# A change to a kernel

A Trainium2 kernel in raw Bass. Each change is traced through the code before it is run; then its result is given, and at the end why.

## The inputs

From the reference program:

~~~python
kernel_name = 'mk_flamingo_gated_d1_seqx_r8_40e133'
~~~

The reference program's inputs, by name, type and shape:

~~~text
x: float32 [32, 128, 128]
ctx_1024: float32 [32, 128, 128]
g_xattn: float32 [1]
g_ffn: float32 [1]
L0_xattn_Wq_w: float32 [128, 128]
L0_xattn_Wq_b: float32 [128]
L0_xattn_Wk_w: float32 [128, 128]
L0_xattn_Wk_b: float32 [128]
L0_xattn_Wv_w: float32 [128, 128]
L0_xattn_Wv_b: float32 [128]
L0_xattn_Wo_w: float32 [128, 128]
L0_xattn_Wo_b: float32 [128]
L0_ffn_norm_scale: float32 [128]
L0_ffn_w_router: float32 [8, 128]
L0_ffn_w_up: float32 [8, 704, 128]
L0_ffn_w_down: float32 [8, 128, 352]
~~~

## The kernel

This version passes the check below. Parts that the changes do not touch are left out, as marked.

~~~python
import concourse.bass as bass
import numpy as np
from concourse import mybir
from contextlib import ExitStack
F32 = mybir.dt.float32
BF16 = mybir.dt.bfloat16
U32 = mybir.dt.uint32
I32 = mybir.dt.int32
ALU = mybir.AluOpType
ACT = mybir.ActivationFunctionType
AX = mybir.AxisListType
B, S, D = 32, 128, 128
NH, DK = 16, 8
NI = NH // 2
E, H = 8, 352
CH = 4
NCH = B // CH
CT = CH * S
# ... lines 19 to 21 left out
NMAX = 2
ROWS = DK * SLOT - NMAX
STACKED = 16 * 2 * len(COMBO_Q)
HC = -(-H // 128)
EW = 2 * H + HC * D
CAP = B * S + 128
# ... lines 28 to 41 stand in the diff
def apart(eng, sem):
    eng.sem_inc(sem, 1)
class Chain:
    def __init__(self, eng, sem, base):
        self.eng, self.sem, self.base, self.n = eng, sem, base, 0
    def link(self, ins):
        self.n += 1
        ins.then_inc(self.sem, 1)
        self.eng.wait_ge(self.sem, self.base + self.n)
def flamingo(nc, x, ctx_in, gates, consts, wqk, bqk, wv, bvb, wo, bob, nscale, wr, wup, wdn, tokrow, out):
    ctx = ExitStack()
    with ctx:
        def sb(name, shape, dt=F32):
            return ctx.enter_context(nc.sbuf_tensor(name, shape, dt))
# ... lines 56 to 69 stand in the diff
        bqk_sb = sb("bqk_sb", [128, 2])
        wv_sb = sb("wv_sb", [128, 128])
        wo_sb, bo_sb, bop = sb("wo_sb", [128, 128]), sb("bo_sb", [3, 128]), sb("bop", [3, 2, 128])
        bhigh, bop3 = sb("bhigh", [3, 3, 128], BF16), sb("bop3", [3, 128], BF16)
        bv3 = sb("bv3", [128, 3])
        warm = sb("warm", [128, 512], BF16)
# ... lines 76 to 78 left out
        tok_sb = sb("tok_sb", [128, B, 2], U32)
        tg, silu_table = sb("tg", [128, 2]), sb("silu_table", [128, 1])
        mhalf = sb("mhalf", [128, 2, CH])
        x_sb = sb("x_sb", [128, B, D])
        ctx_sb = sb("ctx_sb", [128, 2, CH, D])
        xh = sb("xh", [128, CH, D])
        xTs, cTs = sb("xTs", [128, CT]), sb("cTs", [128, CT])
        qa, qb, ka, kb = (sb(n, [128, CT]) for n in ("qa", "qb", "ka", "kb"))
        r1 = sb("r1", [128, 2, CT])
        parts = sb("parts", [128, 2, 3, CT], BF16)
        qs = sb("qs", [128, 2, NI, CT], BF16)
        ks = sb("ks", [128, 2, NI, CT], BF16)
        v9 = sb("v9", [128, 2, CH, NH, DK + 1])
        nmx = sb("nmx", [128, 2, NH])
        mTs = sb("mTs", [NH, 2, NMAX, S], BF16)
        pt = sb("pt", [128, NH, S])
        oT = sb("oT", [128, NH // 4, S])
        rc = sb("rc", [128, NH])
        on, onT = sb("on", [128, D]), sb("onT", [128, D])
# ... lines 98 to 102 left out
        fscale, fbias = sb("fscale", [128, B]), sb("fbias", [128, B])
        xr = sb("xr", [128, 2, CH, 2, RW])
        nTs = sb("nTs", [128, CT])
# ... lines 106 to 111 left out
        cs = sb("cs", [128, E])
        tp, tm = sb("tp", [128, CH, E]), sb("tm", [128, 2, CH, E])
        slf = sb("slf", [128, 2, CH])
        slu = sb("slu", [128, 2, CH, 2], U32)
        sume, rsum = sb("sume", [128, CH]), sb("rsum", [128, CH])
        wf_sb = sb("wf_sb", [128, E * EW])
# ... lines 118 to 124 stand in the diff
        w4, w3 = sb("w4", [1, NT // 4]), sb("w3", [1, NT // 4])
        padrow = sb("padrow", [1, E], I32)
        pad_sb = sb("pad_sb", [128, RW])
        xs = sb("xs", [128, R, RW])
        xT = sb("xT", [128, 2, 128])
        sg, hh = sb("sg", [128, 2, H]), sb("hh", [128, 2, H])
# ... lines 131 to 137 stand in the diff
        heads_ps = HB[:, :].rearrange("p (h d) -> p h d", h=NH)
        mT_ps = SMALL[0:NH, 256:384]
        NW0, NW1, NW2 = 3, 2, 5
        w_in, w2_in, zeroed, cast = sem("w_in"), sem("w2_in"), sem("zeroed"), sem("cast")
        x_in, ctx_in_ = [sem(f"x_in{n}") for n in range(4)], [sem("ctx_in0"), sem("ctx_in1")]
        c_in, g_in, d_warm = sem("c_in"), sem("g_in"), sem("d_warm")
        pe_cT, pe_q, pe_k, pe_bo, d_bo = map(sem, ("pe_cT", "pe_q", "pe_k", "pe_bo", "d_bo"))
        a_cT, a_hq, a_hk, a_mq, a_mk, a_v = map(sem, ("a_cT", "a_hq", "a_hk", "a_mq", "a_mk", "a_v"))
        d_rq, d_rk, p_lq, p_lk, d_mh = map(sem, ("d_rq", "d_rk", "p_lq", "p_lk", "d_mh"))
        stack_in = [sem("stack_in0"), sem("stack_in1")]
        m_in = [sem("m_in0"), sem("m_in1")]
        scattered = [sem("scattered0"), sem("scattered1")]
        pe_s, pe_st, pe_pv, pe_mT, pe_aT, pe_o = map(sem, ("pe_s", "pe_st", "pe_pv", "pe_mT", "pe_aT", "pe_o"))
        pe_xT, pe_v, pe_nT, pe_r, pe_pos = map(sem, ("pe_xT", "pe_v", "pe_nT", "pe_r", "pe_pos"))
        a_tg, a_xh, a_xT, a_exp, a_aT, a_xn, a_nT, a_e = map(
            sem, ("a_tg", "a_xh", "a_xT", "a_exp", "a_aT", "a_xn", "a_nT", "a_e"))
        d_max, d_mT, d_rc, d_on, d_x1, d_q = map(sem, ("d_max", "d_mT", "d_rc", "d_on", "d_x1", "d_q"))
        d_stat, d_ve, d_rs, d_stat2, d_ve2, d_t2, d_sc2, d_rt, d_top, d_m12, d_slot, d_sl, d_pr = map(
            sem, ("d_stat", "d_ve", "d_rs", "d_stat2", "d_ve2", "d_t2", "d_sc2", "d_rt", "d_top", "d_m12",
                  "d_slot", "d_sl", "d_pr"))
        a_oT, pe_heads, d_bn, d_sc, d_tp, d_fs, d_ntg = map(
            sem, ("a_oT", "pe_heads", "d_bn", "d_sc", "d_tp", "d_fs", "d_ntg"))
        d_mx, d_slf = sem("d_mx"), sem("d_slf")
        p_rs, p_k, p_rs2 = map(sem, ("p_rs", "p_k", "p_rs2"))
        d_mb, d_cg, d_zero, a_base = map(sem, ('d_mb', 'd_cg', 'd_zero', 'a_base'))
        out_sem, d_apart, p_apart, s_apart = map(sem, ("out_sem", "d_apart", "p_apart", "s_apart"))
        wf_in, padded = sem("wf_in"), [sem(f"padded{i}") for i in range(2)]
        pe_cnt, pe_ts, pe_tab, d_nt, d_ts, d_tab, d_tc = map(
            sem, ("pe_cnt", "pe_ts", "pe_tab", "d_nt", "d_ts", "d_tab", "d_tc"))
        tile_in = [sem(f"tile_in{r}") for r in range(R)]
# ... lines 168 to 175 stand in the diff
        def is_tile(q, r):
            return not isinstance(q, int) or R * q + r < NT
        def there(n):
            return 0 <= n < NCH
        def real(b):
            return 0 <= b < B
        block = ctx.enter_context(nc.Block())
        @block.sync
        def _(sp):
            def load_x(n):
                sp.dma_start(x_sb[:, CH * n:CH * (n + 1), :], x[CH * n:CH * (n + 1), :, :].rearrange("b s d -> s b d"))\
                    .then_inc(x_in[n % 4], 16)
            def load_ctx(n):
                if n >= 2:
                    sp.wait_ge(pe_cT, n - 1)
                sp.dma_start(ctx_sb[:, n % 2, :, :], ctx_in[CH * n:CH * (n + 1), :, :].rearrange("b s d -> s b d"))\
                    .then_inc(ctx_in_[n % 2], 16)
            def stack(n, t, combos):
                for m in combos:
                    sp.dma_start((qs, ks)[t][m:128:SLOT, n % 2, :, :], parts[:, t, (COMBO_Q, COMBO_K)[t][m], :])\
                        .then_inc(stack_in[n % 2], 16)
            def stack_free(n):
                if n >= 2:
                    sp.wait_ge(pe_st, 16 * (n - 1))
            def stack_q_high(n):
                sp.wait_ge(a_hq, n + 1)
                stack(n, 0, (0, 1, 2))
            def stack_q_low(n):
                sp.wait_ge(a_mq, n + 1)
                stack(n, 0, (3, 4))
                sp.wait_ge(p_lq, n + 1)
                stack(n, 0, (5,))
            def stack_k_high(n):
                sp.wait_ge(a_hk, n + 1)
                stack(n, 1, (0, 3, 5))
            def stack_k_low(n):
                sp.wait_ge(a_mk, n + 1)
                stack(n, 1, (1, 4))
                sp.wait_ge(p_lk, n + 1)
                stack(n, 1, (2,))
            def maxima(b):
                sp.wait_ge(d_mT, b + 1)
                t0 = (b % CH) * S
                for part in range(NMAX):
                    row = ROWS + part
# ... lines 221 to 227 stand in the diff
            load_ctx(0)
            for dst, src in ((con[:, NCA:], consts[:, NCA:]), (wv_sb[:, :], wv)):
                sp.dma_start(dst, src).then_inc(w_in, 16)
            load_x(1)
            load_ctx(1)
            for dst, src in ((bv3[:, :], bvb), (bo_sb[:, :], bob), (wo_sb[:, :], wo), (ns_sb[:, :], nscale),
                             (wr_sb[:, :], wr)):
                sp.dma_start(dst, src).then_inc(w2_in, 16)
            load_x(2)
            sp.wait_ge(d_zero, 1)
# ... lines 238 to 243 left out
            sp.wait_ge(zeroed, 6)
            wf = wf_sb[:, :].rearrange("p (e w) -> p e w", e=E)
            def ffn_weights(u):
                sp.dma_start(wf[:, u, 0:2 * H], wup[:, u * 2 * H:(u + 1) * 2 * H]).then_inc(wf_in, 16)
                n = u - (E - HC)
                if n >= 0:
                    rows_n = min(128, H - 128 * n)
                    sp.dma_start(wf[0:rows_n, :, 2 * H + n * D:2 * H + (n + 1) * D],
                                 wdn[128 * n:128 * n + rows_n, :].rearrange("p (e w) -> p e w", e=E)).then_inc(wf_in, 16)
            for b in range(B):
                c, u = b // CH, b % CH
# ... lines 255 to 260 stand in the diff
                if real(b + 1):
                    maxima(b + 1)
                if u == 0 and there(c + 1):
                    stack_q_low(c + 1)
                    stack_k_high(c + 1)
                if u == 1 and there(c + 1):
# ... lines 267 to 272 stand in the diff
                sp.dma_start(slots_dram[bass.ds(row, 128), :], pad_sb[:, :]).then_inc(padded[0], 16)
            sp.wait_ge(d_tab, 1)
            def body(q):
                for r in range(R):
                    t = R * q + r
                    if r % 2 == 0:
                        pair = sp.value_load(rows2[0:1, bass.ds(R // 2 * q + r // 2, 1)], min_val=0, max_val=4 ** TILE_BITS - 1)
                    if isinstance(q, int) and q == 0 and r == 0:
                        sp.wait_ge(padded[0], 16 * (E // 2))
                        sp.wait_ge(padded[1], 16 * (E - E // 2))
                        sp.wait_ge(scattered[0], 16 + 128 * (NCH // 2))
                        sp.wait_ge(scattered[1], 16 + 128 * (NCH // 2))
                    row = ((pair >> (TILE_BITS * (r % 2))) & (2 ** TILE_BITS - 1)) * 128
                    if counts(t - R + 1):
                        sp.wait_ge(f_x, t - R + 1)
                    if counts(t - R + 1):
                        sp.wait_ge(fd_i, t - R + 1)
                    apart(sp, s_apart)
                    sp.dma_start(xs[:, r, :], slots_dram[bass.ds(row, 128), :]).then_inc(tile_in[r], 16)
            body(0)
            with sp.Fori(1, NT // R) as q:
# ... lines 294 to 312 stand in the diff
                pool.wait_ge(d_ve, n + 1)
                if n:
                    pool.wait_ge(a_xh, n)
                nc.gpsimd.tensor_tensor(rs[:, :], ve[:, :], mhalf[:, 0, :], ALU.pow).then_inc(p_rs, 1)
            def rotate_k(n):
                pool.wait_ge(a_cT, n + 1)
                if n:
                    pool.wait_ge(pe_k, n)
                for dst, tab in ((ka, cosT), (kb, sinT)):
                    last = nc.gpsimd.tensor_tensor(dst[:, :].rearrange("p (k s) -> p k s", k=CH),
                                                   cTs[:, :].rearrange("p (k s) -> p k s", k=CH),
                                                   tab.unsqueeze(1).to_broadcast([128, CH, S]), ALU.mult)
# ... lines 325 to 332 left out
            def slots_ready(c):
                pool.wait_ge(d_slot, c + 1)
                pool.wait_ge(a_xn, c + 1)
                if c == NCH - 1:
                    pool.wait_ge(d_rows, 1)
                pool.wait_ge(d_cg, c + 1)
                apart(pool, p_apart)
            def scatter(c, k, kk):
                if k == 0 and kk == 0:
                    slots_ready(c)
                nc.gpsimd.indirect_dma_start(
                    out=slots_dram, out_offset=bass.IndirectOffsetOnAxis(ap=slu[:, c % 2, k, kk:kk + 1], axis=0),
                    in_=xr[:, c % 2, k, kk, :], in_offset=None).then_inc(scattered[c % 2], 16)
# ... lines 346 to 359 left out
            nc.gpsimd.memset(pad_sb[:, :], 0.0).then_inc(zeroed, 1)
            pool.wait_ge(zeroed, 3)
            nc.gpsimd.memset(pad_sb[:, D:D + 1].bitcast(U32), PAD_ROW).then_inc(zeroed, 1)
            pool.wait_ge(zeroed, 4)
            pool.wait_ge(c_in, 16 * NW0)
            rotate_k(0)
            power(1)
            low(0, 0)
            low(0, 1)
            rotate_k(1)
            power(2)
            nc.gpsimd.memset(qs[:, 1, :, :].bitcast(U32), 0).then_inc(zeroed, 1)
            nc.gpsimd.memset(ks[:, 1, :, :].bitcast(U32), 0x3F803F80).then_inc(zeroed, 1)
            pool.dma_start(slots_dram[TRASH:TRASH + 128, :], pad_sb[:, :]).then_inc(scattered[0], 16)
            low(1, 0)
            for b in range(B):
                c, u = b // CH, b % CH
                if u == 0:
                    if there(c + 1):
                        low(c + 1, 1)
                    if there(c - 3):
                        scatter_between(b, c - 3, 3)
# ... lines 382 to 396 left out
                    if there(c + 3):
                        power(c + 3)
            scatter_rest(NCH - 3, 3)
            power2(NCH - 1)
            scatter_rest(NCH - 2, 0)
# ... lines 402 to 414 stand in the diff
            def normalise(n):
                act.wait_ge(d_rs, n + 1)
                if n:
                    act.wait_ge(pe_xT, n)
                for k in range(CH):
                    last = nc.scalar.activation(xh[:, k, :], x_sb[:, CH * n + k, :], ACT.Identity,
                                                bias=nmr[:, k:k + 1], scale=rs[:, k:k + 1])
# ... lines 422 to 433 left out
            def high(n, t, ps):
# ... lines 435 to 437 left out
                nc.scalar.activation(parts[:, t, 0, :], ps[:, :], ACT.Identity, bias=bqk_sb[:, t:t + 1])\
# ... lines 439 to 448 left out
            def exponent(b, g):
# ... lines 450 to 452 left out
                nc.scalar.activation(pt[:, 4 * g:4 * g + 4, :], STB[g % 2][:, :].rearrange("p (h s) -> p h s", h=4),
                                     ACT.Exp, scale=SCORE_SCALE).then_inc(a_exp, 1)
# ... lines 455 to 459 left out
            def attended(b):
# ... lines 461 to 463 left out
                nc.scalar.activation(onT[:, :], SMALL[:, 0:D], ACT.Copy).then_inc(a_aT, 1)
            def rows(c, batches):
                act.wait_ge(d_sc2, c + 1)
                act.wait_ge(scattered[c % 2], 16 + 128 * (c // 2))
                for k in batches:
                    last = nc.scalar.activation(xr[:, c % 2, k, :, 0:D], x_sb[:, CH * c + k:CH * c + k + 1, :].to_broadcast([128, 2, D]),
# ... lines 470 to 475 stand in the diff
                    act.wait_ge(pe_r, c)
                nc.scalar.activation(nTs[:, :], PR[:, :], ACT.Identity, scale=ns_sb[:, 0:1]).then_inc(a_nT, 1)
            def expert_exp(c):
                act.wait_ge(d_top, c + 1)
                nc.scalar.activation(ee[:, :, :], sub[:, :, :], ACT.Exp).then_inc(a_e, 1)
# ... lines 481 to 483 left out
            act.dma_start(con[:, 0:NCA], consts[:, 0:NCA]).then_inc(c_in, 16)
# ... lines 485 to 512 left out
            for b in range(B + 2 * CH):
# ... lines 514 to 528 left out
                if u == 2 and there(c - 1) and c < NCH:
# ... lines 530 to 539 left out
                    normalise(c + 2)
                if u == 1 and there(c + 2):
                    transposed_ctx(c + 2, PR)
                if u == 1 and there(c - 1):
                    rows(c - 1, (0, 1))
                if u == 2 and there(c - 1):
# ... lines 546 to 560 stand in the diff
                if counts(2 * (t - 1)):
                    act.wait_ge(f_up, 2 * (t - 1))
                nc.scalar.activation(xT[:, r % 2, :], bank[4][:, 0:128], ACT.Identity, scale=ns_sb[:, 0:1])\
                    .then_inc(fa_x, 1)
            def gate(q, r):
                t = R * q + r
                act.wait_ge(f_up, 2 * t + 1)
                if counts(t - 1):
                    act.wait_ge(fd_h, t - 1)
                nc.scalar.activation(sg[:, r % 2, :], bank[2 * (r % 2)][:, 0:H], ACT.Silu).then_inc(fa_g, 1)
            def result(q, r):
                t = R * q + r
                act.wait_ge(f_y, t + 1)
                if counts(16 * q):
                    act.wait_ge(sent[r], 16 * q)
                act.wait_ge(fd_i, t + 1)
                nc.scalar.activation(ys[:, r, :], bank[6 + r % 2][:, 0:D], ACT.Identity, scale=yc[:, r:r + 1]).then_inc(fa_y, 1)
            for r in range(3):
                rows_up(0, r)
                if r:
                    gate(0, r - 1)
            def body(q):
                for r in range(R):
                    if is_tile(*tile_after(q, r, 3)):
                        rows_up(*tile_after(q, r, 3))
# ... lines 586 to 593 stand in the diff
            body(NT // R - 1)
        @block.vector
        def _(dve):
            def bias_parts():
                ch = Chain(dve, d_bo, 0)
                ch.link(nc.vector.tensor_tensor(bop[:, 0, :], SMALL[0:3, 0:D], bo_sb[:, :], ALU.add))
# ... lines 600 to 603 left out
                ch.link(nc.vector.tensor_scalar(bop[:, 0, :], bhigh[:, 0, :], ident[0:3, 0:1], None, ALU.mult))
                ch.link(nc.vector.scalar_tensor_tensor(bop[:, 1, :], bhigh[:, 1, :], ident[0:3, 1:2], bop[:, 0, :],
                                                       ALU.mult, ALU.add))
                nc.vector.scalar_tensor_tensor(bop3[:, :], bhigh[:, 2, :], ident[0:3, 2:3], bop[:, 1, :], ALU.mult, ALU.add)\
                    .then_inc(d_bo, 1)
            def statistics(n):
                dve.wait_ge(x_in[n % 4], 16 * (n // 4 + 1))
                for k in range(CH):
                    last = nc.vector.bn_stats(st6[:, k, :], x_sb[:, CH * n + k, :])
# ... lines 613 to 618 left out
            def widen(n):
                dve.wait_ge(d_stat, 2 * n + 2)
                nc.vector.tensor_scalar(ve[:, :], mv[:, :, 1], 1e-5, None, ALU.add).then_inc(d_ve, 1)
            def shift(n):
                dve.wait_ge(p_rs, n + 1)
                nc.vector.scalar_tensor_tensor(nmr[:, :], mv[:, :, 0], -1.0, rs[:, :], ALU.mult, ALU.mult)\
                    .then_inc(d_rs, 1)
            def rotate_q(n):
# ... lines 627 to 629 left out
                for dst, tab in ((qa, cosT), (qb, sinT)):
                    last = nc.vector.tensor_tensor(dst[:, :].rearrange("p (k s) -> p k s", k=CH),
                                                   xTs[:, :].rearrange("p (k s) -> p k s", k=CH),
                                                   tab.unsqueeze(1).to_broadcast([128, CH, S]), ALU.mult)
                last.then_inc(d_q, 1)
            def remainder(n, t, ps):
# ... lines 636 to 638 left out
                nc.vector.scalar_tensor_tensor(r1[:, t, :], ps[:, :], bqk_sb[:, t:t + 1], parts[:, t, 0, :],
                                               ALU.add, ALU.subtract).then_inc((d_rq, d_rk)[t], 1)
            def maximum(b, g):
                dve.wait_ge(pe_s, 4 * b + g + 1)
                if g == 0 and b >= 2:
                    dve.wait_ge(pe_mT, b - 1)
                at = (g % 2) * NI + 4 * (g // 2)
                nc.vector.tensor_reduce(nmx[:, b % 2, at:at + 4], SB[g % 2][:, :].rearrange("p (h s) -> p h s", h=4),
                                        AX.X, ALU.max, negate=True).then_inc(d_max, 1)
# ... lines 648 to 658 left out
            def divide(b):
# ... lines 660 to 662 left out
                nc.vector.tensor_tensor(on[:, :].rearrange("p (h d) -> p h d", h=NH), heads_ps[:, :, 0:DK],
                                        rc[:, :].unsqueeze(2).to_broadcast([128, NH, DK]), ALU.mult).then_inc(d_on, 1)
            def add_attention(b):
                dve.wait_ge(pe_o, b + 1)
                dve.wait_ge(a_xh, b // CH + 1)
                nc.vector.scalar_tensor_tensor(x_sb[:, b, :], SMALL[:, D:2 * D], tg[:, 0:1], x_sb[:, b, :],
                                               ALU.mult, ALU.add).then_inc(d_x1, 1)
            def statistics1(b):
                dve.wait_ge(d_x1, b + 1)
                nc.vector.bn_stats(st6b[:, b % CH, :], x_sb[:, b, :]).then_inc(d_bn, 1)
            def statistics2(c):
# ... lines 674 to 678 left out
                nc.vector.tensor_scalar(ve2[:, 0, :], mv2[:, :, 1], 1e-5, None, ALU.add)
                nc.vector.tensor_scalar(ve2[:, 1, :], mv2[:, :, 1], 1.0 + 1e-6, 1e-11, ALU.mult, ALU.add).then_inc(d_ve2, 1)
            def scales2(c):
# ... lines 682 to 684 left out
                nc.vector.scalar_tensor_tensor(nb2[:, :], mv2[:, :, 0], -1.0, rs2[:, c % 2, 1, :], ALU.mult, ALU.mult)\
                    .then_inc(d_sc2, 1)
                nc.vector.tensor_scalar(fscale[:, CH * c:CH * c + CH], rs2[:, c % 2, 0, :], tg[:, 1:2], 1.0, ALU.mult, ALU.add)
                nc.vector.scalar_tensor_tensor(fbias[:, CH * c:CH * c + CH], mv2[:, :, 0], ntg[:, 0:1], rs2[:, c % 2, 0, :],
                                               ALU.mult, ALU.mult).then_inc(d_fs, 1)
            def last_rows():
                dve.wait_ge(d_sc2, NCH)
                dve.wait_ge(scattered[1], 16 + 128 * ((NCH - 1) // 2))
                for k in range(CH // 2, CH):
                    last = nc.vector.tensor_scalar(xr[:, 1, k, :, 0:D], x_sb[:, B - CH + k:B - CH + k + 1, :].to_broadcast([128, 2, D]),
                                                   rs2[:, 1, 1, k:k + 1], nb2[:, k:k + 1], ALU.mult, ALU.add)
                last.then_inc(d_rows, 1)
# ... lines 697 to 712 left out
            def choose_masks(c):
                dve.wait_ge(d_top, c + 1)
                nc.vector.tensor_tensor(m12[:, :, :, :], iota4.unsqueeze(1).to_broadcast([128, 2, CH, E]),
                                        idx[:, :, 0:2].rearrange("p k a -> p a k").unsqueeze(3).to_broadcast([128, 2, CH, E]),
                                        ALU.is_equal).then_inc(d_m12, 1)
            def choose_sum(c):
# ... lines 719 to 721 left out
                nc.vector.tensor_tensor(mb[:, :, :], m12[:, 0, :, :], m12[:, 1, :, :], ALU.add).then_inc(d_mb, 1)
            def take_positions(c):
                dve.wait_ge(pe_pos, c + 1)
                nc.vector.tensor_tensor(tp[:, :, :], HB[:, 64:64 + CH * E].rearrange("p (k e) -> p k e", k=CH), ebase4,
                                        ALU.add).then_inc(d_tp, 1)
            def place_rows(c):
                dve.wait_ge(d_tp, c + 1)
                nc.vector.tensor_tensor(tm[:, :, :, :], tp[:, :, :].unsqueeze(1).to_broadcast([128, 2, CH, E]),
                                        m12[:, :, :, :], ALU.mult)
                nc.vector.tensor_reduce(cs[:, :], mb[:, :, :].rearrange("p k e -> p e k"), AX.X, ALU.add).then_inc(d_sl, 1)
                dve.wait_ge(scattered[c % 2], 16 + 128 * (c // 2))
                nc.vector.tensor_copy(xr[:, c % 2, :, :, D:D + 1].bitcast(U32), tok_sb[:, CH * c:CH * c + CH, :].unsqueeze(3))
            def place(c):
                dve.wait_ge(d_sl, c + 1)
                nc.vector.tensor_tensor(carry[:, :], carry[:, :], cs[:, :], ALU.add)
                nc.vector.tensor_reduce(slf[:, :, :], tm[:, :, :, :], AX.X, ALU.add).then_inc(d_slf, 1)
# ... lines 738 to 740 left out
            def probabilities(c, step):
                if step == 0:
                    dve.wait_ge(a_e, c + 1)
                    nc.vector.tensor_reduce(sume[:, :], ee[:, :, :], AX.X, ALU.add).then_inc(d_pr, 1)
# ... lines 745 to 747 left out
                if step == 2:
                    dve.wait_ge(d_pr, 2 * c + 2)
                    nc.vector.scalar_tensor_tensor(xr[:, c % 2, :, :, D + 1], ee[:, :, 0:2], tg[:, 1:2],
                                                   rsum[:, :].unsqueeze(2).to_broadcast([128, CH, 2]), ALU.mult, ALU.mult)\
# ... lines 752 to 758 left out
            nc.vector.memset(xr[:, :, :, :, D + 2:RW], 0.0).then_inc(d_zero, 1)
# ... lines 760 to 774 left out
            nc.vector.tensor_copy(onesb, ones).then_inc(cast, 1)
            dve.wait_ge(a_tg, 1)
            nc.vector.tensor_scalar(ntg[:, :], tg[:, 1:2], -1.0, None, ALU.mult).then_inc(d_ntg, 1)
# ... lines 778 to 787 left out
            for g in range(4):
                maximum(0, g)
# ... lines 790 to 792 left out
            for g in range(4):
                maximum(1, g)
            remainder(1, 0, HB)
            remainder(1, 1, PR)
            for b in range(B + 2 * CH):
                c, u = b // CH, b % CH
                if real(b + 2):
                    maximum(b + 2, 0)
# ... lines 801 to 803 left out
                if real(b + 2):
                    maximum(b + 2, 1)
# ... lines 806 to 828 left out
                if real(b + 2):
                    maximum(b + 2, 2)
# ... lines 831 to 838 left out
                if u == 2 and c == NCH:
# ... lines 840 to 842 left out
                if real(b + 2):
                    maximum(b + 2, 3)
# ... lines 845 to 860 left out
            ch.link(nc.vector.tensor_scalar(cnt_i[:, :], PB[0:E, 0:1], 127.0, None, ALU.add))
            ch.link(nc.vector.tensor_scalar(nt_i[:, :], cnt_i[:, :], 7, None, ALU.arith_shift_right))
            nc.vector.tensor_tensor(padrow[:, :], PB[0:1, 8:8 + E], ebase4[0:1, 0, :], ALU.add)
            nc.vector.tensor_copy(ntf[:, :], nt_i[:, :]).then_inc(d_nt, 1)
            dve.wait_ge(pe_ts, 1)
            ch.link(nc.vector.tensor_copy(tsf[:, :], PB[0:E, 16:17]))
            nc.vector.scalar_tensor_tensor(tc[:, :], tsf[:, :], -1.0, exp_tile, ALU.mult, ALU.add)
            ch.link(nc.vector.tensor_tensor(tef[:, :], tsf[:, :], ntf[:, :], ALU.add))
# ... lines 869 to 883 stand in the diff
                dve.wait_ge(tile_in[r], 16 * (q + 1))
                if counts(16 * q):
                    dve.wait_ge(sent[r], 16 * q)
                nc.vector.tensor_copy(yi[:, r:r + 1], xs[:, r, D:D + 1].bitcast(U32))
                nc.vector.tensor_copy(yc[:, r:r + 1], xs[:, r, D + 1:D + 2]).then_inc(fd_i, 1)
            def hidden(q, r):
                t = R * q + r
                dve.wait_ge(fa_g, t + 1)
                dve.wait_ge(f_up, 2 * t + 2)
                if counts(t - 1):
                    dve.wait_ge(f_hT, t - 1)
                nc.vector.tensor_tensor(hh[:, r % 2, :], sg[:, r % 2, :], bank[2 * (r % 2) + 1][:, 0:H], ALU.mult)\
                    .then_inc(fd_h, 1)
            def hidden_down(q, r):
                t = R * q + r
                dve.wait_ge(f_hT, t + 1)
                if counts(t - 1):
# ... lines 901 to 914 left out
                    if is_tile(*tile_after(q, r, 3)):
                        result_rows(*tile_after(q, r, 3))
                    if is_tile(*tile_after(q, r, 1)):
                        hidden_down(*tile_after(q, r, 1))
            body(0)
# ... lines 920 to 932 stand in the diff
            def keep_warm(ps, n):
                for _ in range(n):
                    mm(ps[:, :], warm[:, 0:128], warm[:, :], start=True, stop=True)
            def transposes_x(n, ps):
                pe.wait_ge(a_xh, n + 1)
                if n >= 2:
                    pe.wait_ge(a_v, n)
                for k in range(CH):
                    last = nc.tensor.transpose(ps[:, k * S:(k + 1) * S], xh[:, k, :], ident)
                last.then_inc(pe_xT, 1)
            def transposes_ctx(n, ps):
# ... lines 944 to 946 left out
                for k in range(CH):
                    last = nc.tensor.transpose(ps[:, k * S:(k + 1) * S], ctx_sb[:, n % 2, k, :], ident)
                last.then_inc(pe_cT, 1)
            def project_q(n, ps):
# ... lines 951 to 953 left out
                mm(ps[:, :], wqk_sb[:, 0, :], qa[:, :], start=True, stop=False)
                mm(ps[:, :], wqk_sb[:, 1, :], qb[:, :], start=False, stop=True).then_inc(pe_q, 1)
            def project_k(n, ps):
# ... lines 957 to 961 left out
                mm(ps[:, :], wqk_sb[:, 2, :], ka[:, :], start=True, stop=False)
                mm(ps[:, :], wqk_sb[:, 3, :], kb[:, :], start=False, stop=True).then_inc(pe_k, 1)
            def project_v(n, ps):
# ... lines 965 to 967 left out
                for k in range(CH):
                    last = mm(ps[:, k * D:(k + 1) * D], cTs[:, k * S:(k + 1) * S], wv_sb[:, :], start=True, stop=True)
                last.then_inc(pe_v, 1)
            def scores(b, g):
                c, t0 = b // CH, (b % CH) * S
# ... lines 973 to 976 left out
                for k in range(4):
                    i, row = 4 * (g // 2) + k, (g % 2) * 64
                    last = mm(SB[g % 2][:, k * S:(k + 1) * S], qs[row:row + ROWS, c % 2, i, t0:t0 + S],
                              ks[row:row + ROWS, c % 2, i, t0:t0 + S], start=True, stop=True)
                last.then_inc(pe_s, 1)
            def scores_by_key(b, g):
                c, t0 = b // CH, (b % CH) * S
# ... lines 984 to 987 left out
                for k in range(4):
                    i, row = 4 * (g // 2) + k, (g % 2) * 64
                    last = mm(STB[g % 2][:, k * S:(k + 1) * S], ks[row:row + 64, c % 2, i, t0:t0 + S],
                              qs[row:row + 64, c % 2, i, t0:t0 + S], start=True, stop=True)
                last.then_inc(pe_st, 1)
            def weighted_values(b, g):
# ... lines 994 to 999 left out
                for k in range(4):
                    last = mm(PVB[32 * k:32 * k + DK + 1, g * S:(g + 1) * S], v9[:, c % 2, b % CH, 4 * g + k, :],
                              pt[:, 4 * g + k, :], start=True, stop=True)
                last.then_inc(pe_pv, 1)
            def heads_by_query(b):
# ... lines 1005 to 1014 left out
                for g in range(NH // 4):
                    last = nc.tensor.transpose(HB[:, g * S:(g + 1) * S], oT[:, g, :], ident)
# ... lines 1017 to 1022 left out
            def transpose_attended(b):
                pe.wait_ge(d_on, b + 1)
                pe.wait_ge(d_mT, min(b + 3, B))
                nc.tensor.transpose(SMALL[:, 0:D], on[:, :], ident).then_inc(pe_aT, 1)
            def project_out(b):
                pe.wait_ge(a_aT, b + 1)
                mm(SMALL[:, D:2 * D], onT[:, :], wo_sb[:, :], start=True, stop=False)
                mm(SMALL[:, D:2 * D], onesb[0:3, :], bop3[:, :], start=False, stop=True).then_inc(pe_o, 1)
            def transpose_rows(c):
                pe.wait_ge(a_xn, c + 1)
                pe.wait_ge(d_rq, min(c + 4, NCH))
                pe.wait_ge(d_rk, min(c + 3, NCH))
                pe.wait_ge(a_v, min(c + 3, NCH))
                for k in range(CH):
                    if c == NCH - 1 and k == CH // 2:
                        pe.wait_ge(d_rows, 1)
                    last = nc.tensor.transpose(PR[:, k * S:(k + 1) * S], xr[:, c % 2, k, 0, 0:D], ident)
                last.then_inc(pe_nT, 1)
            def router(c, b):
                pe.wait_ge(a_nT, c + 1)
                pe.wait_ge(d_on, min(b, B))
                if c:
                    pe.wait_ge(d_tp, c)
                for k in range(CH):
                    last = mm(HB[:, k * E:(k + 1) * E], nTs[:, k * S:(k + 1) * S], wr_sb[:, :], start=True, stop=True)
                last.then_inc(pe_r, 1)
            def positions(c, b):
                pe.wait_ge(d_mb, c + 1)
                pe.wait_ge(d_on, min(b, B))
                for k in range(CH):
                    dst = HB[:, 64 + k * E:64 + (k + 1) * E]
                    mm(dst, upperb, mb[:, k, :], start=True, stop=False)
                    for kk in range(k):
                        mm(dst, onesb, mb[:, kk, :], start=False, stop=False)
                    last = mm(dst, onesb, carry[:, :], start=False, stop=True)
# ... lines 1058 to 1073 left out
            mm(SMALL[0:3, 0:D], bv3[:, :], wo_sb[:, :], start=True, stop=True).then_inc(pe_bo, 1)
# ... lines 1075 to 1089 left out
            for b in range(B + 2 * CH):
# ... lines 1091 to 1130 left out
                    weighted_values(b, 3)
                if real(b - 1):
                    project_out(b - 1)
            pe.wait_ge(d_slot, NCH)
            mm(PB[0:E, 0:1], carry[:, :], onesb[:, 0:1], start=True, stop=True)
            mm(PB[0:1, 8:8 + E], onesb[:, 0:1], carry[:, :], start=True, stop=True).then_inc(pe_cnt, 1)
# ... lines 1137 to 1143 stand in the diff
            def experts_from(n):
                w = pe.value_load(word[0:1, bass.ds(n, 1)], min_val=0, max_val=8 ** 7 - 1)
                return [((w >> (3 * r)) & 7) * EW for r in range(7)]
            def transpose_tile(q, r):
                t = R * q + r
                pe.wait_ge(tile_in[r], 16 * (q + 1))
                if counts(t):
                    pe.wait_ge(fa_x, t)
                nc.tensor.transpose(bank[4][:, 0:128], xs[:, r, 0:D], ident).then_inc(f_x, 1)
            def up(q, r, w):
                t = R * q + r
                pe.wait_ge(fa_x, t + 1)
                if counts(t - 1):
                    pe.wait_ge(fd_h, t - 1)
                mm(bank[2 * (r % 2)][:, 0:H], xT[:, r % 2, :], wf_sb[:, bass.ds(w + H, H)], start=True, stop=True)\
                    .then_inc(f_up, 1)
                mm(bank[2 * (r % 2) + 1][:, 0:H], xT[:, r % 2, :], wf_sb[:, bass.ds(w, H)], start=True, stop=True)\
                    .then_inc(f_up, 1)
            def transpose_hidden(q, r):
                t = R * q + r
                pe.wait_ge(fd_h, t + 1)
                if counts(t):
# ... lines 1166 to 1170 left out
            def down(q, r, w):
                t = R * q + r
                pe.wait_ge(fd_hT, t + 1)
                if counts(t - 1):
                    pe.wait_ge(fa_y, t - 1)
                for n in range(HC):
                    wide = min(128, H - 128 * n)
                    last = mm(bank[6 + r % 2][:, 0:D], hT[0:wide, r % 2, 128 * n:128 * n + 128],
                              wf_sb[0:wide, bass.ds(w + 2 * H + n * D, D)], start=(n == 0), stop=(n == HC - 1))
# ... lines 1180 to 1201 left out
            with pe.Fori(1, NT // R - 1) as q:
                body(q)
            body(NT // R - 1)
def lay_out(inp):
    f = np.float32
    half = D // 2
    a = {k: np.asarray(v) for k, v in inp.items()}
# ... lines 1209 to 1211 left out
    wqk = np.stack([wq.T, np.roll(wq, half, axis=1).T, wk.T, np.roll(wk, half, axis=1).T], axis=1)
    bqk = np.concatenate([stacked(a["L0_xattn_Wq_b"]), stacked(a["L0_xattn_Wk_b"])], axis=1)
    pos = np.arange(1, S + 1, dtype=f)[:, None]
    theta = f(10000.0) ** (f(-2.0) * np.arange(half, dtype=f) / f(D))
    angle = pos * theta.astype(f)
    cos = np.repeat(np.cos(angle), 2, axis=1).T.astype(f)
    sin = np.repeat(np.sin(angle), 2, axis=1).T.astype(f)
    sin = np.concatenate([sin[half:], -sin[:half]])
    grid = np.arange(128)
    con = np.concatenate([
        np.eye(128, dtype=f), cos, sin, (grid[:, None] < grid[None, :]).astype(f), np.ones((128, 128), f),
        np.broadcast_to(np.tile(np.arange(E, dtype=f), CH), (128, CH * E)),
# ... lines 1224 to 1231 stand in the diff
    return dict(
        x=a["x"], ctx_in=a["ctx_1024"],
        gates=r(np.concatenate([a["g_xattn"], a["g_ffn"]])[None, :], (128, 2)), consts=con, wqk=wqk, bqk=bqk,
        wv=a["L0_xattn_Wv_w"].T[:, order], bvb=np.repeat(a["L0_xattn_Wv_b"][order][:, None], 3, axis=1),
        wo=a["L0_xattn_Wo_w"].T[order], bob=np.repeat(a["L0_xattn_Wo_b"][None, :], 3, axis=0),
        nscale=a["L0_ffn_norm_scale"][:, None], wr=a["L0_ffn_w_router"].T,
        wup=a["L0_ffn_w_up"].transpose(2, 0, 1).reshape(D, E * 2 * H),
        wdn=a["L0_ffn_w_down"].transpose(2, 0, 1).reshape(H, E * D),
        tokrow=tok.astype(np.uint32))
def kernel(**inputs):
# ... lines 1242 to 1245 left out
    for name, value in lay_out(inputs).items():
        value = np.ascontiguousarray(value)
        arrays[f"in_{name}"] = value
        args[name] = nc.dram_tensor(f"in_{name}", value.shape, mybir.dt.from_np(value.dtype), kind="ExternalInput").ap()
    args["out"] = nc.dram_tensor("out_0", (B, S, D), F32, kind="ExternalOutput").ap()
# ... lines 1251 to 1253 left out
~~~

## The check

Each version is built for the chip and then run in the instruction-level simulator with its race detector on. The run must end, and the outputs must be finite and agree with the reference within bounds. A version can fail by a data race, a semaphore race, a deadlock, NaN or inf, wrong values, a read of memory that it has not written, or a refusal by the build. The simulator fills memory that was never written with NaN and refuses most reads of bytes that still belong to an earlier tile.

## Change 1, to the kernel above

~~~diff
--- before.py
+++ after.py
@@ -28,14 +28,13 @@
 TRASH = E * CAP
 TILE_BITS = (TRASH // 128).bit_length()
 SLOTS = 128 * 2 ** TILE_BITS
-YR = 4
 R = 8
 NT = -(-(2 * B * S + E * 127) // 128)
 NT += -NT % R
 RW = 132
 NCA = 3 * 128
 WARM1, WARM2 = 24, 12
-PAD_ROW = 2 * B * S
+PAD_ROW = B * S
 SCORE_SCALE = float(1.0 / np.sqrt(np.float32(DK)))
 def counts(value):
     return not isinstance(value, int) or value > 0
@@ -56,14 +55,14 @@
         def sem(name):
             return ctx.enter_context(nc.semaphore(name))
         slots_dram = nc.dram_tensor("slots_dram", [SLOTS, RW], F32, kind="Internal").ap()
-        result_dram = nc.dram_tensor("result_dram", [2 * B * S, D], F32, kind="Internal").ap()
-        con = sb("con", [128, 5 * 128 + 64 + 2 + 2 * NT])
+        con = sb("con", [128, 5 * 128 + 64 + 2 + 3 * NT])
         ident, cosT, sinT = con[:, 0:128], con[:, 128:256], con[:, 256:384]
         upper, ones = con[:, 384:512], con[:, 512:640]
         iota4 = con[:, 640:672].rearrange("p (k e) -> p k e", k=CH)
         ebase4 = con[:, 672:704].rearrange("p (k e) -> p k e", k=CH)
         exp_no, exp_tile = con[0:E, 704:705], con[0:E, 705:706]
         tile_no, place8 = con[0:E, 706:706 + NT], con[0:1, 706 + NT:706 + 2 * NT]
+        order16 = con[0:1, 706 + 2 * NT:706 + 3 * NT]
         conb = sb("conb", [128, 3, 128], BF16)
         identb, upperb, onesb = conb[:, 0, :], conb[:, 1, :], conb[:, 2, :]
         wqk_sb = sb("wqk_sb", [128, 4, 128])
@@ -118,7 +117,8 @@
         cnt_i, nt_i = sb("cnt_i", [E, 1], I32), sb("nt_i", [E, 1], I32)
         ntf, tsf, tef, tc = (sb(n, [E, 1]) for n in ("ntf", "tsf", "tef", "tc"))
         s1, sel = sb("s1", [E, NT]), sb("sel", [E, NT])
-        tabv = sb("tabv", [E, 2, NT])
+        tabv = sb("tabv", [E, 3, NT])
+        orderf, order = sb("orderf", [1, NT]), sb("order", [1, NT], I32)
         rows2 = sb("rows2", [1, NT // 2], I32)
         word = sb("word", [1, NT // 4], I32)
         shifted, odd = sb("shifted", [1, NT // 4 + 1, 4]), sb("odd", [1, NT // 2])
@@ -131,7 +131,6 @@
         hT = sb("hT", [128, 2, HC * 128])
         ys = sb("ys", [128, R, D])
         yi, yc = sb("yi", [128, R], U32), sb("yc", [128, R])
-        yl = sb("yl", [128, YR, CH, 2, D])
         bank = [ctx.enter_context(nc.psum_tensor(f"bank{i}", [128, 512], F32)) for i in range(8)]
         SB, STB, PVB, SMALL, HB, PR = bank[0:2], bank[2:4], bank[4], bank[5], bank[6], bank[7]
         PB = PR
@@ -168,8 +167,6 @@
         sent = [sem(f"sent{r}") for r in range(R)]
         f_x, f_up, f_hT, f_y = map(sem, ("f_x", "f_up", "f_hT", "f_y"))
         fa_x, fa_g, fa_y, fd_i, fd_h, fd_hT = map(sem, ("fa_x", "fa_g", "fa_y", "fd_i", "fd_h", "fd_hT"))
-        back_in = [sem(f"back_in{r}") for r in range(YR)]
-        d_o, d_o1 = sem("d_o"), sem("d_o1")
         d_rows = sem("d_rows")
         def tile_after(q, r, k):
             return q + (r + k) // R, (r + k) % R
@@ -221,7 +218,7 @@
                     sp.dma_start(qs[row:128:64, b // CH % 2, :, t0:t0 + S], mTs[:, b % 2, part, :])\
                         .then_inc(m_in[b % 2], 16)
             def store(c):
-                sp.wait_ge(d_o, c + 1)
+                sp.wait_ge(a_base, c + 1)
                 sp.dma_start(out[CH * c:CH * (c + 1), :, :].rearrange("b s d -> s b d"), x_sb[:, CH * c:CH * (c + 1), :])\
                     .then_inc(out_sem, 16)
             load_x(0)
@@ -255,6 +252,8 @@
                 if u == 0 and there(c + 1):
                     stack_free(c + 1)
                     stack_q_high(c + 1)
+                if u == 1 and there(c - 2):
+                    store(c - 2)
                 if u == 2 and there(c + 4):
                     load_x(c + 4)
                     load_ctx(c + 4)
@@ -267,6 +266,8 @@
                     stack_k_low(c + 1)
                 if 8 <= b < 8 + E:
                     ffn_weights(b - 8)
+            store(NCH - 2)
+            store(NCH - 1)
             sp.wait_ge(d_nt, 1)
             for e in range(E // 2):
                 row = sp.value_load(padrow[0:1, e:e + 1], min_val=0, max_val=TRASH - 128)
@@ -294,19 +295,6 @@
                 body(q)
             for r in range(R):
                 sp.wait_ge(sent[r], 16 * (NT // R))
-            def fetch(c):
-                if counts(c - YR + 1):
-                    sp.wait_ge(d_o, c - YR + 1)
-                sp.dma_start(yl[:, c % YR, :, :, :], result_dram[c * 2 * CT:(c + 1) * 2 * CT, :]
-                             .rearrange("(b s k) d -> s b k d", s=S, k=2)).then_inc(back_in[c % YR], 16)
-            for c in range(YR):
-                fetch(c)
-            for c in range(NCH - 1):
-                store(c)
-                if c + YR < NCH:
-                    fetch(c + YR)
-            store(NCH - 1)
-            sp.wait_ge(out_sem, 16 * NCH)
         @block.gpsimd
         def _(pool):
             def power(n):
@@ -402,13 +390,22 @@
             scatter_rest(NCH - 1, 0)
             def send(q):
                 for r in range(R):
-                    pool.wait_ge(fa_y, R * q + r + 1)
+                    t = R * q + r
+                    if counts(t):
+                        landed = pool.value_load(order[0:1, bass.ds(t, 1)], min_val=1, max_val=16 * (NT // R))
+                        pool.wait_ge(sent[(r - 1) % R], landed)
+                    if r >= 2 or counts(q):
+                        pool.wait_ge(sent[(r - 2) % R], 16 * (q + (r - 2) // R + 1))
+                    pool.wait_ge(fa_y, t + 1)
                     apart(pool, p_apart)
                     nc.gpsimd.indirect_dma_start(
-                        out=result_dram, out_offset=bass.IndirectOffsetOnAxis(ap=yi[:, r:r + 1], axis=0),
-                        in_=ys[:, r, :], in_offset=None, bounds_check=PAD_ROW - 1, oob_is_err=False)\
+                        out=out.rearrange("b s d -> (b s) d"), out_offset=bass.IndirectOffsetOnAxis(ap=yi[:, r:r + 1], axis=0),
+                        in_=ys[:, r, :], in_offset=None, bounds_check=PAD_ROW - 1, oob_is_err=False, compute_op=ALU.add)\
                         .then_inc(sent[r], 16)
-            with pool.Fori(0, NT // R) as q:
+            pool.wait_ge(out_sem, 16 * NCH)
+            pool.wait_ge(d_tab, 1)
+            send(0)
+            with pool.Fori(1, NT // R) as q:
                 send(q)
         @block.scalar
         def _(act):
@@ -470,6 +467,14 @@
                                                 ACT.Identity, bias=nb2[:, k:k + 1], scale=rs2[:, c % 2, 1, k:k + 1])
                 if CH - 1 in batches or c == NCH - 1:
                     last.then_inc(a_xn, 1)
+            def base(c):
+                act.wait_ge(d_fs, c + 1)
+                if c == NCH - 1:
+                    act.wait_ge(d_rows, 1)
+                for b in range(CH * c, CH * (c + 1)):
+                    last = nc.scalar.activation(x_sb[:, b, :], x_sb[:, b, :], ACT.Identity,
+                                                bias=fbias[:, b:b + 1], scale=fscale[:, b:b + 1])
+                last.then_inc(a_base, 1)
             def rows_transposed(c):
                 act.wait_ge(pe_nT, c + 1)
                 if c:
@@ -546,15 +551,13 @@
                     rows_transposed(c - 1)
                 if u == 3 and there(c + 2):
                     middle(c + 2, 0)
+                if u == 3 and there(c - 1):
+                    base(c - 1)
             nc.scalar.activation(silu_table[:, :], tg[:, 0:1], ACT.Silu)
-            act.wait_ge(d_fs, NCH)
             act.wait_ge(d_nt, 1)
             for e in range(E // 2, E):
                 row = act.value_load(padrow[0:1, e:e + 1], min_val=0, max_val=TRASH - 128)
                 act.dma_start(slots_dram[bass.ds(row, 128), :], pad_sb[:, :]).then_inc(padded[1], 16)
-            def base(b):
-                nc.scalar.activation(x_sb[:, bass.ds(b, 1), :], x_sb[:, bass.ds(b, 1), :], ACT.Identity,
-                                     bias=fbias[:, bass.ds(b, 1)], scale=fscale[:, bass.ds(b, 1)]).then_inc(a_base, 1)
             def rows_up(q, r):
                 t = R * q + r
                 act.wait_ge(f_x, t + 1)
@@ -586,8 +589,6 @@
                     if is_tile(*tile_after(q, r, 2)):
                         gate(*tile_after(q, r, 2))
                     result(q, r)
-                    if r % 2 and not (isinstance(q, int) and q == NT // R - 1):
-                        base(4 * q + r // 2)
             body(0)
             with act.Fori(1, NT // R - 1) as q:
                 body(q)
@@ -869,15 +870,18 @@
             ch.link(nc.vector.tensor_scalar(s1[:, :], tile_no, tsf[:, 0:1], None, ALU.is_ge))
             ch.link(nc.vector.scalar_tensor_tensor(sel[:, :], tile_no, tef[:, 0:1], s1[:, :], ALU.is_lt, ALU.mult))
             nc.vector.scalar_tensor_tensor(tabv[:, 0, :], tile_no, tc[:, 0:1], sel[:, :], ALU.add, ALU.mult)
-            nc.vector.tensor_scalar(tabv[:, 1, :], sel[:, :], exp_no, None, ALU.mult).then_inc(d_ts, 1)
+            nc.vector.tensor_scalar(tabv[:, 1, :], sel[:, :], exp_no, None, ALU.mult)
+            nc.vector.scalar_tensor_tensor(tabv[:, 2, :], tile_no, tsf[:, 0:1], sel[:, :], ALU.is_equal, ALU.mult).then_inc(d_ts, 1)
             dve.wait_ge(pe_tab, 1)
             pairs = PB[0:1, 32:32 + NT].rearrange("p (n two) -> p n two", two=2)
             ch.link(nc.vector.tensor_scalar(odd[:, :], pairs[:, :, 1], float(TRASH // 128), float(2 ** TILE_BITS), ALU.add, ALU.mult))
             nc.vector.scalar_tensor_tensor(rows2[:, :], pairs[:, :, 0], float(TRASH // 128), odd[:, :], ALU.add, ALU.add)
             ch.link(nc.vector.tensor_tensor(shifted[:, 0:NT // 4, :].rearrange("p q r -> p (q r)"), PB[0:1, 32 + NT:32 + 2 * NT],
                                             place8, ALU.mult))
+            nc.vector.scalar_tensor_tensor(orderf[:, :], PB[0:1, 32 + 2 * NT:32 + 3 * NT], 16.0, order16, ALU.mult, ALU.add)
             nc.vector.tensor_reduce(w4[:, :], shifted[:, 0:NT // 4, :], AX.X, ALU.add)
             ch.link(nc.vector.tensor_reduce(w3[:, :], shifted[:, 1:NT // 4 + 1, 0:3], AX.X, ALU.add))
+            nc.vector.tensor_scalar(order[:, :], orderf[:, :], 1.0, None, ALU.max)
             nc.vector.scalar_tensor_tensor(word[:, :], w3[:, :], float(8 ** 4), w4[:, :], ALU.mult, ALU.add).then_inc(d_tab, 1)
             def result_rows(q, r):
                 t = R * q + r
@@ -920,13 +924,6 @@
             with dve.Fori(1, NT // R - 1) as q:
                 body(q)
             body(NT // R - 1)
-            dve.wait_ge(a_base, B)
-            for c in range(NCH):
-                rows_c = x_sb[:, CH * c:CH * (c + 1), :]
-                dve.wait_ge(back_in[c % YR], 16 * (c // YR + 1))
-                nc.vector.tensor_tensor(rows_c, rows_c, yl[:, c % YR, :, 0, :], ALU.add).then_inc(d_o1, 1)
-                dve.wait_ge(d_o1, c + 1)
-                nc.vector.tensor_tensor(rows_c, rows_c, yl[:, c % YR, :, 1, :], ALU.add).then_inc(d_o, 1)
         @block.tensor
         def _(pe):
             mm = nc.tensor.matmul
@@ -1137,7 +1134,7 @@
             pe.wait_ge(d_nt, 1)
             mm(PB[0:E, 16:17], upper[0:E, 0:E], ntf[:, :], start=True, stop=True).then_inc(pe_ts, 1)
             pe.wait_ge(d_ts, 1)
-            mm(PB[0:1, 32:32 + 2 * NT], ones[0:E, 0:1], tabv[:, :, :].rearrange("p a t -> p (a t)"), start=True, stop=True)\
+            mm(PB[0:1, 32:32 + 3 * NT], ones[0:E, 0:1], tabv[:, :, :].rearrange("p a t -> p (a t)"), start=True, stop=True)\
                 .then_inc(pe_tab, 1)
             pe.wait_ge(d_tab, 1)
             pe.wait_ge(wf_in, 16 * (E + HC))
@@ -1224,8 +1221,9 @@
         np.broadcast_to(np.tile(np.arange(E, dtype=f) * f(CAP), CH), (128, CH * E)),
         grid[:, None].astype(f), ((grid[:, None] * CAP - TRASH) // 128).astype(f),
         np.broadcast_to(np.arange(NT, dtype=f), (128, NT)),
-        np.broadcast_to(f(8) ** (np.arange(NT) % 4).astype(f), (128, NT))], axis=1)
-    tok = (np.arange(B)[None, :, None] * S + grid[:, None, None]) * 2 + np.arange(2)[None, None, :]
+        np.broadcast_to(f(8) ** (np.arange(NT) % 4).astype(f), (128, NT)),
+        np.broadcast_to((16 * np.maximum((np.arange(NT) - 1) // R, 0)).astype(f), (128, NT))], axis=1)
+    tok = np.repeat((np.arange(B)[None, :] * S + grid[:, None])[:, :, None], 2, axis=2)
     r = np.broadcast_to
     order = np.array([2 * (4 * (g // 2) + k) + g % 2 for g in range(4) for k in range(4)])
     order = (order[:, None] * DK + np.arange(DK)[None, :]).reshape(-1)
~~~

### Trace

1. Hunks in order.
 - Constants: `YR` goes, and `PAD_ROW` becomes B*S = 4096.
 - DRAM and `con`: `result_dram` goes, `con` widens to 706+3*NT, and `order16` is a new view.
 - SBUF: `tabv` gets 3 rows, `orderf` and `order` are new, `yl` goes.
 - Semaphores: `back_in`, `d_o`, `d_o1` go.
 - SP: `store` waits on `a_base` per chunk and moves into the loop and behind it; the fetch tail goes.
 - Pool: `send` accumulates into `out`, with waits on neighbouring tiles from `order`.
 - ACT: `base(c)` per chunk at u == 3; the old per-batch `base` and `act.wait_ge(d_fs, NCH)` go.
 - DVE: third `tabv` row, `orderf`, `order`; the final adds go.
 - PE: the table matmul is 3*NT wide.
 - Host: `consts` gets NT columns, and `tok` loses its factor 2.

2. Sizes. 2*4096 + 8*127 = 9208, over 128 and rounded up is 72, a multiple of 8, so NT = 72 and NT // R = 9. `con` has 706 + 216 = 922 columns. The host builds 5*128 + 32 + 32 + 2 + 72 + 72 + 72 = 922, with `order16` at 850..921, matching the view. The matmul writes PB columns 32..247, 216 fp32, within one 512-column bank and clear of columns 0, 8..15 and 16. Removing `yl` frees 16 KiB per partition, far more than the additions take.

3. Table on DVE. `tabv[:, 2, :]` reads `tile_no`, `tsf` and `sel`; its `then_inc(d_ts, 1)` is the last of the three table writes, so PE sees all rows. `orderf` takes one PSUM input and one SBUF input, which is legal. Is `orderf` finished when `order` reads it? Between them `ch.link(... w3 ...)` waits for a later DVE instruction to complete, which covers it. `order` precedes the `word` instruction that raises `d_tab`, and pool has `pool.wait_ge(d_tab, 1)` before its first load. The number of chain links is unchanged.

4. What `order[t]` says. A tile is marked 1 if it is the first of an expert: `tile_no` equals `tsf`, and `sel` excludes empty experts. So order[t] = 16*((t-1)//8) + 16*first, at least 1. For t = 9 first: 32 on `sent[0]`, which is tile 8 landed (tiles 0 and 8 use it). Not first: 16, tile 0 landed. For t = 8 first: 16 on `sent[7]`, tile 7 landed. For t = 71 first: 16*8+16 = 144 on `sent[6]`, tile 70, its ninth trip. The maximum 144 equals `max_val`. No wait asks for an increment not already issued.

5. Second wait. For r >= 2 it is `16*(q+1)` on `sent[r-2]`, tile t-2. For r = 0, (r-2)//R = -1, so 16*q on `sent[6]`, tile 8q-2. For r = 1 it is 16*q on `sent[7]`, tile 8q-1. q = 0 skips both cases. Thus all tiles up to t-2 have landed before tile t is issued.

6. Can two accumulates touch one row at once? The Trainium skill's DMA page warns that an accumulating DMA loses writes landing between its read and write. Only t-1 and t can overlap. If t opens an expert, t-1 is awaited in full. Otherwise either t is a trash tile, whose pads are skipped (step 8), or both belong to one expert, and `m12` marks a token's two choices by separate top indices, so a token is in an expert once; rows are disjoint. The same argument makes indices unique within one DMA. The selection code itself is left out in part.

7. Low waits: t = 1 not first waits `sent[0] >= 1`, an intermediate value of a 16-count DMA. Does correctness rest on it? No: rows are disjoint, and t = 2 waits for 16. Later, by step 5, the lower values were already reached and ordered, so a newer increment cannot substitute for an older one.

8. Pads. `PAD_ROW` = 4096 is written as bits into `pad_sb`, and `bounds_check=PAD_ROW - 1` = 4095 with `oob_is_err=False` skips it; out has rows 0..4095. `tok` is b*S+s with shape [128, 32, 2], both copies equal, so both choices add into the same row. Trash tiles carry pads only. Accumulation is issued from gpsimd, where the skill's DMA page places it.

9. Is `out` written before it is read by the add? `pool.wait_ge(out_sem, 16 * NCH)` is 128, eight stores of 16, the complete total, so all have landed. In the loop, u == 1 gives `store(0)`..`store(5)` for c = 2..7; `store(NCH - 2)` and `store(NCH - 1)` add two. Eight in all.

10. `base(c)` overwrites x_sb in place. Its input comes from `add_attention`; `d_fs` is raised by `scales2` after the statistics. Readers of old values: `rows(c, ...)` on ACT, which base follows through the wait on `pe_nT` in `rows_transposed(c)`, since PE's `transpose_rows(c)` waits on `a_xn`, and `last_rows` on DVE for batches 30 and 31, for which base has `act.wait_ge(d_rows, 1)`. `d_fs` reaches c+1 when `fbias` of that chunk is written, and previous DVE reads precede it. `normalise` was awaited through `a_xh` in `add_attention`. There is a slot per batch in x_sb, so `load_x(c + 4)` overwrites nothing. Base trips: b = 7 gives chunk 0, b = 35 gives chunk 7; the loop runs to 39.

11. Can ACT stall for ever in base? `rows` at u == 1 already waits `d_sc2`; `d_fs` follows two DVE instructions later. For chunk 7, `last_rows` needs `scattered[1]` at 16+384 = 400, met by chunks 1, 3 and 5, the condition `rows` uses too. Pool issues these before the new `out_sem` wait.

12. Can SP stall in `store(c-2)` at b = 4c+1? It needs ACT's b = 4c-1. SP has by then issued `maxima(4c+1)`, the stacks for chunk c and loads through c+3. Visible ACT work at 4c-1 needs nothing later; some lines of the ACT and PE loops are left out, which leaves a small doubt. After the loop, `store(7)` needs base 7, independent of the pads SP issues next.

13. Ends and removed waits. SP still waits 144 on every `sent[r]`, so the final adds land. `ys` and `yi` reuse keeps its `sent[r]` waits at 16*q in `result` and `result_rows`. The removed DVE tail and the fetch leave no waiter on their semaphores.

14. Register use: `landed` adds seven loads in `send(0)` and eight in the loop. The Trainium skill does not give a register limit; SP and PE do similar loads. Register-valued waits already occur in SP.

15. The riskiest access is the accumulate of tile t while t-1 is in flight; `pool.wait_ge(sent[(r - 1) % R], landed)` closes it at expert boundaries, and the t-2 wait elsewhere. No fault followed from the printed lines. The forecast is a pass.

Verdict before the run: it passes the check (chance of passing: 82 in 100).

### Result

The version failed with a semaphore race.

~~~text
SemaphoreRace: Pool (I-1134) waits for semaphore $211 sent0 >= 1, which can be met part-way through Pool (I-1122) (incremented it to 16): on hardware the wait may pass before all of it has landed.
~~~

## Trying a fix

The message names Pool's wait for `sent0` >= 1 and the DMA that brings `sent0` to 16. In `send(0)` these are the register-valued wait of tile 1 and the accumulate of tile 0. Tile 1 opens no expert here, so `orderf` is 0 and the change's `ALU.max` with 1.0 makes it 1. Step 7 saw this wait and excused it because the rows are disjoint, yet a count of 1 marks no finished DMA. Tiles 2 to 8 carry the same slip on `sent[1]` to `sent[7]`. Where a wait is to be met by a DMA that may still be in flight, a repair must give it only whole multiples of 16 whose increments were issued. Clamping at 16 does so for all eight tiles. Raising `order16` on the host instead would turn an expert's first tile into 32, which never arrives in time.

~~~diff
--- before.py
+++ after.py
@@ -393,5 +393,5 @@
                     t = R * q + r
                     if counts(t):
-                        landed = pool.value_load(order[0:1, bass.ds(t, 1)], min_val=1, max_val=16 * (NT // R))
+                        landed = pool.value_load(order[0:1, bass.ds(t, 1)], min_val=16, max_val=16 * (NT // R))
                         pool.wait_ge(sent[(r - 1) % R], landed)
                     if r >= 2 or counts(q):
@@ -882,5 +882,5 @@
             nc.vector.tensor_reduce(w4[:, :], shifted[:, 0:NT // 4, :], AX.X, ALU.add)
             ch.link(nc.vector.tensor_reduce(w3[:, :], shifted[:, 1:NT // 4 + 1, 0:3], AX.X, ALU.add))
-            nc.vector.tensor_scalar(order[:, :], orderf[:, :], 1.0, None, ALU.max)
+            nc.vector.tensor_scalar(order[:, :], orderf[:, :], 16.0, None, ALU.max)
             nc.vector.scalar_tensor_tensor(word[:, :], w3[:, :], float(8 ** 4), w4[:, :], ALU.mult, ALU.add).then_inc(d_tab, 1)
             def result_rows(q, r):
~~~

Tiles 1 to 8 now wait for the whole of the preceding tile, whose DMA Pool has already issued, so no deadlock follows. From tile 9 the values stay multiples of 16. A lower one there is safe, because the newer DMA on that semaphore was issued after the older one had landed. The remaining risk is a hidden fault in later trips, such as the detector objecting to two accumulates into `out` in flight together. Chance of passing: 86 in 100.

The patched version passed the check.

The run confirms that the clamp at 16 cures the fault for the check; the patched version was not run on a chip. It adds more order than the disjoint rows need: tiles 1 to 8 can no longer overlap the tile before them, while accumulation into `out` stays. The run does not test the new `min_val` alone. "Tiles 2 to 8 carry the same slip" is too wide: one that opens an expert already got 16.

## Why change 1 failed

The rule of the check is that a wait must not be satisfiable part-way through a DMA's increment of 16. The Trainium skill's DMA page agrees on the meaning: only the full 16 says that all data landed.

Nothing in the order of Pool's instructions supplied the rest. Tile t-1 is issued just before tile t, and the fixed wait reaches back only to t-2.

On a chip the early pass seems harmless (not run): it equals no wait, and tiles of one expert hold different tokens. Distinct choices per token rest partly on unprinted selection lines.

On a chip. Only the checker objects to this; by the code and the pages no harm to the result on a chip follows (not run).

The trace in hindsight. For t = 1, step 7 asked only whether the data needed the wait. It did not ask whether the check refuses a wait that an unfinished increment can meet, although a semaphore race is listed as a failure of its own. The printed `ALU.max` with 1.0, `min_val=1` and the increment of 16 showed the mismatch before the run. Step 7 also named only t = 1.

Step 4 recorded "at least 1" and tested only whether waits could be met, not whether they could be met too early. Step 15 weighed only the overlap of tiles t-1 and t, and credited the wrong guard: inside an expert the t-2 wait does not cover tile t-1, and only the disjoint rows of step 6 make that overlap harmless.

From t = 9 the second half of step 7 holds: an increment that the wait did not count is ordered after the ones that it counted. The patched version keeps these values and passed.

To carry over. When a wait value is loaded from a computed table, evaluate its smallest entries against the semaphore's step: a threshold that falls inside a DMA's rise of 16, such as 1, is a semaphore race for the check if that DMA may still be in flight, even where the wait was meant to do nothing.
